# A change to a kernel

A Trainium2 kernel in raw Bass. Each change is traced through the code before it is run; then its result is given, and at the end why.

## The inputs

From the reference program:

~~~python
kernel_name = 'mk_xattn_seq_d4_seqx_r8_2e4dce'
~~~

The reference program's inputs, by name, type and shape:

~~~text
x: float32 [4, 256, 256]
ctx_2048: float32 [4, 256, 256]
mask_BxS2_bf1: bool [4, 256]
L0_xattn_ln1_w: float32 [256]
L0_xattn_ln1_b: float32 [256]
L0_xattn_ln2_w: float32 [256]
L0_xattn_ln2_b: float32 [256]
L0_xattn_maa_x: float32 [256]
L0_xattn_maa_w1: float32 [256, 160]
L0_xattn_maa_w2: float32 [5, 32, 256]
L0_xattn_maa_stack: float32 [5, 256]
L0_xattn_time_decay: float32 [256]
L0_xattn_decay_w1: float32 [256, 64]
L0_xattn_decay_w2: float32 [64, 256]
L0_xattn_faaaa: float32 [32, 8]
L0_xattn_Wr: float32 [256, 256]
L0_xattn_Wk: float32 [256, 256]
L0_xattn_Wv: float32 [256, 256]
L0_xattn_Wg: float32 [256, 256]
L0_xattn_Wo: float32 [256, 256]
L0_xattn_gn_w: float32 [256]
L0_xattn_gn_b: float32 [256]
L0_xattn_ffn_maa_k: float32 [256]
L0_xattn_ffn_maa_r: float32 [256]
L0_xattn_ffn_Wk: float32 [256, 256]
L0_xattn_ffn_Wr: float32 [256, 256]
L0_xattn_ffn_Wv: float32 [256, 256]
L1_xattn_Wq: float32 [256, 256]
L1_xattn_Wk: float32 [256, 256]
L1_xattn_Wv: float32 [256, 256]
L1_xattn_Wo: float32 [256, 256]
L1_xattn_ln_gamma: float32 [256]
L1_xattn_ln_beta: float32 [256]
L1_xattn_gate: float32 [1]
L2_xattn_ln1_w: float32 [256]
L2_xattn_ln1_b: float32 [256]
L2_xattn_ln2_w: float32 [256]
L2_xattn_ln2_b: float32 [256]
L2_xattn_maa_x: float32 [256]
L2_xattn_maa_w1: float32 [256, 160]
L2_xattn_maa_w2: float32 [5, 32, 256]
L2_xattn_maa_stack: float32 [5, 256]
L2_xattn_time_decay: float32 [256]
L2_xattn_decay_w1: float32 [256, 64]
L2_xattn_decay_w2: float32 [64, 256]
L2_xattn_faaaa: float32 [32, 8]
L2_xattn_Wr: float32 [256, 256]
L2_xattn_Wk: float32 [256, 256]
L2_xattn_Wv: float32 [256, 256]
L2_xattn_Wg: float32 [256, 256]
L2_xattn_Wo: float32 [256, 256]
L2_xattn_gn_w: float32 [256]
L2_xattn_gn_b: float32 [256]
L2_xattn_ffn_maa_k: float32 [256]
L2_xattn_ffn_maa_r: float32 [256]
L2_xattn_ffn_Wk: float32 [256, 256]
L2_xattn_ffn_Wr: float32 [256, 256]
L2_xattn_ffn_Wv: float32 [256, 256]
L3_xattn_ln1_scale: float32 [256]
L3_xattn_ln1_offset: float32 [256]
L3_xattn_wq1: float32 [256, 2048]
L3_xattn_bq1: float32 [2048]
L3_xattn_wk1: float32 [256, 2048]
L3_xattn_bk1: float32 [2048]
L3_xattn_wv1: float32 [256, 2048]
L3_xattn_bv1: float32 [2048]
L3_xattn_wo1: float32 [2048, 256]
L3_xattn_bo1: float32 [256]
L3_xattn_bias_k1: float32 [1, 1, 16, 128]
L3_xattn_bias_v1: float32 [1, 1, 16, 128]
L3_xattn_ln2_scale: float32 [256]
L3_xattn_ln2_offset: float32 [256]
L3_xattn_wq2: float32 [256, 2048]
L3_xattn_bq2: float32 [2048]
L3_xattn_wk2: float32 [256, 2048]
L3_xattn_bk2: float32 [2048]
L3_xattn_wv2: float32 [256, 2048]
L3_xattn_bv2: float32 [2048]
L3_xattn_wo2: float32 [2048, 256]
L3_xattn_bo2: float32 [256]
L3_xattn_bias_k2: float32 [1, 1, 16, 128]
L3_xattn_bias_v2: float32 [1, 1, 16, 128]
L3_xattn_ln_mlp_scale: float32 [256]
L3_xattn_ln_mlp_offset: float32 [256]
L3_xattn_w_fc1: float32 [256, 1024]
L3_xattn_b_fc1: float32 [1024]
L3_xattn_w_fc2: float32 [1024, 256]
L3_xattn_b_fc2: float32 [256]
~~~

## The kernel

This version passes the check below. Parts that the changes do not touch are left out, as marked.

~~~python
from contextlib import ExitStack
import concourse.bass as bass
from concourse import mybir
F32 = mybir.dt.float32
F32R = mybir.dt.float32r
U8 = mybir.dt.uint8
ALU = mybir.AluOpType
ACT = mybir.ActivationFunctionType
AX_X = mybir.AxisListType.X
P = 128
B, T, E = 4, 256, 256
NTOK = B * T
C = E // P
TILES = NTOK // P
HALF = 512
S = 8
EPS = 1e-5
H1, D1 = 16, 16
HPC = P // D1
H3, D3 = 16, 128
KEYS = T + 2
F3 = 1024
FT = F3 // P
W1, W2, DW1, DW2 = 0, 2 * 256, 2 * 256 + 5 * 256, 2 * 256 + 5 * 256 + 2 * 128
WK, WV, WR, WG, WO, FK, FR, FV = (DW2 + 256 + 512 * i for i in range(8))
NW = FV + 512
LN1W, LN1B, LN2W, LN2B, MAAX, STACK, TD, GNW, GNB, FMK, FMR = 0, 2, 4, 6, 8, 10, 20, 22, 24, 26, 28
UCOL = 30
NV = UCOL + S
G1, B1, GATE, LN3, BFC1 = 0, 2, 4, 5, 17
BQ, BK, BIASK = (BFC1 + FT + 32 * i for i in range(3))
HMASK = BIASK + 32
NVA = HMASK + HPC
MOST_NEGATIVE = -3.0e38
MIX = [1, 0, 2, 3, 4]
POOL_K = 3
def build_program(nc, x_in, ctx_in, mask_in, prev_in, s0_in, const_in, wrk_in, vec_in, veca_in,
                  w1l_in, w3_in, wv_in, rows_in, bv_in, biasv_in, fc1_in, fc2_in, out):
    with ExitStack() as stack:
        def sem(name):
            return stack.enter_context(nc.semaphore(name))
        def sb(name, shape, dt=F32, where=stack):
            return where.enter_context(nc.sbuf_tensor(name, shape, dt))
        X = sb("X", [P, TILES, E])
        XNT = sb("XNT", [P, TILES, E])
        STAT = sb("STAT", [P, TILES, 6])
        MV = sb("MV", [P, TILES, 2])
        VE = sb("VE", [P, 3, TILES])
        CONST = sb("CONST", [P, 3, P])
        IDENT, CENTER, MEAN8 = CONST[:, 0, :], CONST[:, 1, :], CONST[:, 2, :]
        EPSC = sb("EPSC", [P, 1])
        VEC = sb("VEC", [P, 2, NV])
        VECA = sb("VECA", [P, NVA])
        PREV = sb("PREV", [P, 2, TILES])
# ... lines 55 to 62 left out
        CF = sb("CF", [P, T])
        with ExitStack() as scope:
            AR = sb("AR", [P, 14 * 2048 + 2056], F32, scope)
            WRK = sb("WRK", [P, NW], F32, scope)
        with ExitStack() as scope:
# ... lines 68 to 72 left out
            MASKB = sb("MASKB", [P, B * T], F32, scope)
            P1R = sb("P1R", [P, 4 * 2 * T], F32, scope)
            PT1 = sb("PT1", [P, 2, 2, T], F32, scope)
            VM = sb("VM", [P, 2, TILES, P], F32, scope)
            ZV = sb("ZV", [P, TILES, D1], F32, scope)
# ... lines 78 to 80 left out
            RI1 = sb("RI1", [P, 2, 2], F32, scope)
            GT = sb("GT", [P, 1], F32, scope)
            CARRY = sb("CARRY", [P, 1], F32, scope)
        P1 = P1R[:, :].rearrange("p (n k t) -> p n k t", n=4, k=2)
        XT1 = P1R[:, :].rearrange("p (c t) -> p c t", c=C)
        AOT = XT1
        with ExitStack() as scope:
            HF = sb("HF", [P, C, NTOK], F32, scope)
            Hh = sb("Hh", [P, C, NTOK], F32R, scope)
            Hl = sb("Hl", [P, C, NTOK], F32R, scope)
            WQK = sb("WQK", [P, 2, E], F32, scope)
# ... lines 92 to 106 left out
            HB = sb("HB", [P, 2, 3], F32, scope)
            BV = sb("BV", [P, 2 * D3], F32, scope)
# ... lines 109 to 117 left out
            PB = sb("PB", [P, TILES, 32], F32, scope)
            PBT = sb("PBT", [32, NTOK], F32, scope)
            BVD = sb("BVD", [P, H3, 32], F32, scope)
            WAUX = sb("WAUX", [32, E], F32, scope)
        WOALL = KV1[:, :, :].rearrange("p k (h e) -> p (k h) e", e=E)
# ... lines 123 to 127 left out
        def slot(i, n=1):
            return AR[:, i * 2048:(i + n) * 2048]
        def fm(i):
            return slot(i).rearrange("p (a t) -> p a t", a=8)
        XN = AR[:, 14 * 2048:14 * 2048 + 2056].rearrange("p (a t) -> p a t", a=8)
        SX = fm(1)
        X5 = [fm(2), fm(3), fm(4)]
        KT, VT, RT, WT = (fm(i) for i in (5, 6, 7, 8))
        KS, VS, RS, WS = (fm(i) for i in (9, 10, 11, 12))
        M1 = slot(11).rearrange("p (m t) -> p m t", m=2)
        DT = slot(13)[:, 0:NTOK]
        TH = fm(0)
        G2 = fm(13)
        RK, T1 = fm(4), fm(1)
        AK = [fm(2), fm(3)]
        MK = [fm(8), fm(0)]
        SS = [AR[:, 5 * 2048 + 2056 * i:5 * 2048 + 2056 * (i + 1)].rearrange("p (d t) -> p d t", d=S)
              for i in (0, 1)]
        AS, ATT, SQ, SD, YT = (fm(i) for i in (4, 9, 10, 11, 12))
        XK, XR, KK, KK2, RR, FT1 = (fm(i) for i in (2, 3, 4, 5, 6, 7))
        CRAW = slot(9).rearrange("p (m d) -> p m d", m=TILES)
        AT = fm(12)
        banks = [stack.enter_context(nc.psum_tensor(f"bank{i}", [P, 512], F32)) for i in range(8)]
# ... lines 151 to 175 left out
        xt_ready, q1_proj, q1_hi, q1_lo, km_hi, km_lo, vm_clear, vm_ready = (
            sem(n) for n in ("xt_ready", "q1_proj", "q1_hi", "q1_lo", "km_hi", "km_lo", "vm_clear", "vm_ready"))
        sc_ready, sc_masked, sc_max, p1_ready, p1_inv, p1_scaled, p1_turned, pt_out, pv_done = (
            sem(n) for n in ("sc_ready", "sc_masked", "sc_max", "p1_ready", "p1_inv", "p1_scaled", "p1_turned",
                             "pt_out", "pv_done"))
        ao_turned, out1_ready = sem("ao_turned"), sem("out1_ready")
# ... lines 182 to 201 left out
        def lnw(li, col, c):
            return VEC[:, li, col + c:col + c + 1]
# ... lines 204 to 217 left out
        def ln_act(act, n):
            act.wait_ge(ln_var, n + 1)
            nc.scalar.activation(VE[:, 1, :], VE[:, 0, :], ACT.Sqrt).then_inc(ln_root, 1)
        def turn(pe, src, c, hf):
            for k in range(4):
                last = nc.tensor.transpose(banks[2 * c + hf][:, k * P:(k + 1) * P],
                                           src[:, 4 * hf + k, c * P:(c + 1) * P], IDENT)
            last.then_inc(turned, 1)
        def ln_turn(pe, n):
            for hf in range(2):
                pe.wait_ge(ln_rows, TILES * n + 4 * hf + 4)
                for c in range(C):
                    turn(pe, XNT, c, hf)
        TURN_ORDER = [(c, hf) for hf in range(2) for c in range(C)]
        def g_par(j):
            return j % 2
        PRODUCT_BANKS = (3, 5, 6, 7)
        PROJ = [[("v", 1), ("qk", 4)], [("v", 2), ("qk", 5)], [("v", 3), ("qk", 6)], [("qk", 7)], [("qk", 8)],
                [("qk", 9)], [("qk", 10)], [("v", 4), ("qk", 11)]]
        PROLOGUE = [("qk", 0), ("qk", 1), ("v", 0), ("qk", 2), ("qk", 3)]
        def slots(case):
            return [[x for x in PROJ[s] if case != "last" or s < 4]
                    + ([("o", s - 3)] if case != "first" or s >= 3 else []) for s in range(8)]
        def flat(case):
            return [x for y in slots(case) for x in y]
        def earlier(line):
            step = {"qk": 8, "v": 4, "o": 8}
            return [(k, n - step[k]) for k, n in line]
        def products(case, s):
# ... lines 247 to 249 left out
            elif case == "end":
                at, before = len(PROLOGUE + flat("first") + flat("last")), flat("last")[-4:]
                line = todo = [("o", 5), ("o", 6), ("o", 7)]
            else:
                at = len(PROLOGUE) + (0 if case == "first" else len(flat("first")))
                before = PROLOGUE[-4:] if case == "first" else earlier(flat("steady")[-4:])
                line, todo = flat(case), slots(case)[s]
                k = sum(len(y) for y in slots(case)[:s])
                return [(*x, PRODUCT_BANKS[(at + k + m) % 4], (before + line)[k + m]) for m, x in enumerate(todo)]
            return [(*x, PRODUCT_BANKS[(at + m) % 4], (before + line)[m]) for m, x in enumerate(todo)]
        def wait_taken(eng, I, product):
            if product is not None:
                kind, n = product
                if kind == "qk":
                    eng.wait_ge(qk_lo, 8 * I + n + 1)
                elif kind == "v":
                    eng.wait_ge(v_added, 4 * I + n + 1)
                else:
                    eng.wait_ge(o_added, 8 * I + n + 1)
        def attention_pairs(eng, a, pair):
            pair(8 * a, "first")
            with eng.Fori(8 * a + 1, 8 * a + 7) as i:
                pair(i, "steady")
            pair(8 * a + 7, "last")
        def lagged(case, s, lag):
            return not (case == "first" and s < lag)
        @block.sync
        def _(sp):
# ... lines 278 to 284 left out
            def to_scan(src, dst, name):
                for b in range(B):
                    for c in range(C):
                        p0 = 32 * b + 16 * c
                        sp.dma_start(dst[p0:p0 + 16, :, :], src[:, 4 * c + b, :]).then_inc(moved[name], 16)
            def rwkv_moves(li):
                for n, (src, dst, name) in enumerate(((WT, WS, "w"), (KT, KS, "k"), (VT, VS, "v"),
                                                      (RT, RS, "r"))):
                    if name == "w":
                        sp.wait_ge(decay_e, 4 * (li + 1))
                    else:
                        sp.wait_ge(proj_out, 18 * li + 2 + 4 * (n + 1))
                    to_scan(src, dst, name)
# ... lines 298 to 307 left out
            def load_qk(H):
                sp.dma_start(WQK[:, :, :], w3_in[bass.ds(H, 1), :, 0:2, :].rearrange("o p w e -> p (o w) e")
                             ).then_inc(ld_wqk, 16)
            def load_wo(H):
                sp.dma_start(WO3[:, :], w3_in[bass.ds(H, 1), :, 2, :].rearrange("o p e -> p (o e)")).then_inc(ld_wo3, 16)
            def load_wv(I):
                sp.dma_start(WV3[:, :, :], wv_in[bass.ds(I, 1), :, :, :].rearrange("o p c e -> p (o c) e")
                             ).then_inc(ld_wv, 16)
            def load_bv(I):
                sp.dma_start(BV[:, :], bv_in[bass.ds(I, 1), :].to_broadcast([P, 2 * D3])).then_inc(ld_bv, 16)
            def load_aux(a):
                sp.dma_start(WOALL, w3_in[H3 * a:H3 * (a + 1), :, 2, :].rearrange("h p e -> p h e")).then_inc(ld_wo, 16)
                sp.dma_start(BVD[:, :, :], biasv_in[a]).then_inc(ld_aux, 16)
                sp.wait_ge(waux_out, a + 1)
                sp.dma_start(WAUX[16:17, :], rows_in[a:a + 1, :]).then_inc(ld_bo, 16)
# ... lines 323 to 372 left out
        def _(pe):
            def proj(bank, w, col, rhs, hf, m=0, stride=E):
                for c in range(C):
                    last = nc.tensor.matmul(banks[bank][:, :], w[:, col + stride * c + P * m:col + stride * c + P * m + P],
                                            rhs[:, 4 * c + 2 * hf:4 * c + 2 * hf + 2, :], start=(c == 0),
                                            stop=(c == C - 1))
                return last
            def rows(bank, w, rhs, pair):
                for k in range(2):
                    m = 2 * pair + k
                    for c in range(C):
                        last = nc.tensor.matmul(banks[bank][:, k * E:(k + 1) * E],
                                                rhs[:, 4 * c + m // 2, (m % 2) * P:(m % 2) * P + P],
                                                w[:, c * E:(c + 1) * E], start=(c == 0), stop=(c == C - 1))
                return last
# ... lines 388 to 402 left out
            def rwkv(li, n_ln, xs):
# ... lines 404 to 410 left out
                def mix(n):
                    j = MIX[n]
                    for q in range(4):
                        c, hf = q // 2, q % 2
                        if n:
                            pe.wait_ge(mix_scaled, 20 * li + 4 * n + q - 3)
                        nc.tensor.matmul(banks[q][:, :], WRK[:, W2 + 256 * j + P * c:W2 + 256 * j + P * c + P],
                                         M1[:, j // 4, hf * HALF:(hf + 1) * HALF], start=True,
                                         stop=True).then_inc(mix_ready, 1)
                def project(n, col):
                    pe.wait_ge(x5_ready, 20 * li + 4 * (n + 1))
                    for q in range(4):
                        if n == 1:
                            pe.wait_ge(decay_e, 4 * li + q + 1)
                        else:
                            pe.wait_ge(proj_out, 18 * li + 2 + 4 * (n - 1) + q + 1)
                        proj(4 + q, WRK, col, X5[n % 3], q % 2, q // 2).then_inc(proj_ready, 1)
# ... lines 428 to 444 left out
                for k in range(9):
                    for q in range(4):
                        if k == 0:
                            pe.wait_ge(bonus_ready, li + 1)
                            src = T1
                        else:
                            pe.wait_ge(read_out, 8 * li + k)
                            src = MK[(k - 1) % 2]
# ... lines 453 to 482 left out
            def unit_scores(i, j, c):
                g, h, b = 8 * i + j, 2 * i + j // 4, j % 4
                if b in (0, 2):
                    pe.wait_ge(km_lo, 2 * h + 1 + b // 2)
                if not (isinstance(i, int) and g < 2):
                    pe.wait_ge(sc_max, g - 1)
                for tt in range(2):
                    qs = slice((2 * b + tt) * P, (2 * b + tt) * P + P)
                    ks = slice(b * T, (b + 1) * T)
                    for n, (q, k) in enumerate(((Q1h, KMh), (Q1h, KMl), (Q1l, KMh))):
                        last = nc.tensor.matmul(banks[g_par(j)][:, tt * T:(tt + 1) * T], q[:, c, qs],
                                                k[:, (j // 4) % 2, ks], start=(n == 0), stop=(n == 2))
                last.then_inc(sc_ready, 1)
            def unit_turn(i, j):
                g = 8 * i + j
                pe.wait_ge(p1_scaled, g + 1)
                if not (isinstance(g, int) and g < 2):
                    pe.wait_ge(pt_out, g - 1)
                for ss in range(2):
                    for tt in range(2):
                        last = nc.tensor.transpose(banks[2 + g_par(j)][:, ss * T + tt * P:ss * T + (tt + 1) * P],
                                                   P1[:, j % 4, tt, ss * P:(ss + 1) * P], IDENT)
                last.then_inc(p1_turned, 1)
            def unit_values(i, j, c):
                g, h, b = 8 * i + j, 2 * i + j // 4, j % 4
                first = isinstance(h, int) and h % HPC == 0
                if b == 0:
                    pe.wait_ge(vm_ready, 2 * h + 2)
                pe.wait_ge(pt_out, g + 1)
                for ss in range(2):
                    last = nc.tensor.matmul(banks[4 + 2 * c + b // 2][:, (b % 2) * T:(b % 2 + 1) * T],
                                            VM[:, (j // 4) % 2, 2 * b + ss, :],
                                            PT1[:, g_par(j), ss, :], start=(first and ss == 0), stop=(ss == 1),
                                            skip_group_check=True)
                last.then_inc(pv_done, 1)
            def audio():
                pe.wait_ge(x_sum, 8)
                for c, hf in TURN_ORDER:
                    turn(pe, X, c, hf)
                pe.wait_ge(xt_ready, 4)
                for q in range(4):
                    proj(4 + q, W1L[:, 0, :, :].rearrange("p c e -> p (c e)"), 0,
                         XT1[:, :, :].rearrange("p c (b t) -> p (c b) t", b=B), q % 2, q // 2).then_inc(q1_proj, 1)
                pe.wait_ge(q1_lo, 4)
                def body(i, c):
                    c_before = 0 if isinstance(i, int) and i == 4 else c
                    for j in range(8):
                        unit_scores(i, j, c)
                        if not (isinstance(i, int) and 8 * i + j < 2):
                            unit_turn(i, j - 2)
                        if not (isinstance(i, int) and 8 * i + j < 3):
                            unit_values(i, j - 3, c_before if j < 3 else c)
                for c in range(C):
                    body(4 * c, c)
                    with pe.Fori(4 * c + 1, 4 * c + 4) as i:
                        body(i, c)
                unit_turn(8, -2)
                unit_values(8, -3, 1)
                unit_turn(8, -1)
                unit_values(8, -2, 1)
                unit_values(8, -1, 1)
                pe.wait_ge(ao_turned, 4)
                for pair in range(4):
                    rows(pair, W1L[:, 3, :, :].rearrange("p c e -> p (c e)"),
                         AOT[:, :, :].rearrange("p c (b t) -> p (c b) t", b=B), pair).then_inc(out1_ready, 1)
            context()
            rwkv(0, 1, 0)
            audio()
            rwkv(1, 3, 12)
            def three(out_, lh, ll, rh, rl, first, last):
                nc.tensor.matmul(out_, lh, rh, start=first, stop=False)
                nc.tensor.matmul(out_, lh, rl, start=False, stop=False)
                return nc.tensor.matmul(out_, ll, rh, start=False, stop=last)
            def product(I, kind, n, bank, before):
                wait_taken(pe, I, before)
                if kind == "qk":
                    pr, hf, w = (n // 4) % 2, (n // 2) % 2, n % 2
                    pe.wait_ge(wqk_lo, 2 * I + n // 4 + 1)
                    rh, rl = ((Hh, Hl), (CTh, CTl))[w]
                    for c in range(C):
                        cs, ts = slice(c * D3, (c + 1) * D3), slice(hf * HALF, (hf + 1) * HALF)
                        last = three(banks[bank][:, :], WQKh[:, pr, w, cs], WQKl[:, pr, w, cs], rh[:, c, ts],
                                     rl[:, c, ts], c == 0, c == C - 1)
                    last.then_inc(qk_full, 1)
                elif kind == "v":
                    pe.wait_ge(wv_lo, I + n // 4 + 1)
                    for k in range(2):
                        for c in range(C):
                            ts = slice((2 * (n % 4) + k) * P, (2 * (n % 4) + k + 1) * P)
                            last = three(banks[bank][:, k * 2 * D3:(k + 1) * 2 * D3], CTh[:, c, ts], CTl[:, c, ts],
                                         WVh[:, c, :], WVl[:, c, :], c == 0, c == C - 1)
                    last.then_inc(v_full, 1)
                else:
                    pr = (n // 4) % 2
                    pe.wait_ge(c3_lo, 8 * I + n + 1)
# ... lines 578 to 583 left out
            def scores3(I, s):
                par, b, G = s // 4, s % 4, 8 * I + s
                pe.wait_ge(qk_lo, 8 * I + 4 * par + 2 * (b // 2) + 2)
                pe.wait_ge(key_lo, 2 * I + par + 1)
                for tt in range(2):
                    if not (isinstance(G, int) and G < 1):
                        pe.wait_ge(p3_ready, 2 * G - 1 + tt)
                    ts = slice((2 * b + tt) * P, (2 * b + tt + 1) * P)
                    three(banks[tt][:, 0:KEYS], Q3h[:, par, ts], Q3l[:, par, ts], K3h[:, par, b, :],
                          K3l[:, par, b, :], True, True).then_inc(s3_ready, 1)
            def turn3(I, s):
                G = 8 * I + s
                pe.wait_ge(p3_scaled, 2 * G + 2)
                if not (isinstance(G, int) and G < 1):
                    pe.wait_ge(pt3_lo, G)
                for ss in range(2):
                    for tt in range(2):
                        last = nc.tensor.transpose(banks[2][:, ss * T + tt * P:ss * T + (tt + 1) * P],
                                                   P3[:, s % 2, tt, ss * P:(ss + 1) * P], IDENT)
                last.then_inc(p3_turned, 1)
            def values3(I, s):
                G, b, ds_ = 8 * I + s, s % 4, slice((s // 4 % 2) * D3, (s // 4 % 2 + 1) * D3)
                pe.wait_ge(pt3_lo, G + 1)
                pe.wait_ge(v_lo, 4 * I + (b + 1 if s >= 0 else b - 3))
                if not (isinstance(G, int) and G < 1):
                    pe.wait_ge(c3_lo, G)
                for ss in range(2):
                    m = 2 * b + ss
                    last = three(banks[4][:, 0:T], V3h[:, m, ds_], V3l[:, m, ds_],
                                 PT3h[:, s % 2, ss, :], PT3l[:, s % 2, ss, :], ss == 0, ss == 1)
                last.then_inc(c3_ready, 1)
            def pair(I, case):
# ... lines 616 to 630 left out
            def bias_products(a):
                pe.wait_ge(ld_wo, 16 * (a + 1))
                pe.wait_ge(ld_aux, 16 * (a + 1))
                for h in range(H3):
                    last = nc.tensor.matmul(banks[4][0:32, 0:E], BVD[:, h, :], WOALL[:, h, :], start=(h == 0),
                                            stop=(h == H3 - 1))
                last.then_inc(aux_ready, 1)
# ... lines 638 to 693 left out
        def _(act):
# ... lines 695 to 713 left out
            def shifted_rows(li, n_ln, n_turn, w, b, prev):
                ln_act(act, n_ln)
                nc.scalar.copy(XN[:, :, 0], PREV[:, prev, :]).then_inc(xn_ready, 1)
                for i, (c, hf) in enumerate(TURN_ORDER):
                    act.wait_ge(turned, 4 * n_turn + i + 1)
                    nc.scalar.activation(XN[:, 4 * c + 2 * hf:4 * c + 2 * hf + 2, 1:T + 1],
                                         banks[2 * c + hf][:, :].rearrange("p (b t) -> p b t", b=2), ACT.Identity,
                                         scale=lnw(li, w, c), bias=lnw(li, b, c)).then_inc(xn_ready, 1)
            def take(q, dst, func=ACT.Copy, sem_=None, **kw):
                c, hf = q // 2, q % 2
                return nc.scalar.activation(dst[:, 4 * c + 2 * hf:4 * c + 2 * hf + 2, :],
                                            banks[4 + q][:, :].rearrange("p (b t) -> p b t", b=2), func, **kw)
            def rwkv(li, n_ln, n_turn):
# ... lines 727 to 749 left out
                for k in range(S):
                    if k >= 2:
                        act.wait_ge(read_out, 8 * li + k - 1)
                    else:
                        act.wait_ge(moved["v" if k else "k"], 128 * (li + 1))
                        act.wait_ge(moved["r"], 128 * (li + 1))
                    nc.scalar.copy(SS[k % 2][:, :, 0], S0[:, S * k:S * k + S]).then_inc(state0, 1)
# ... lines 757 to 774 left out
                    sl = slice(4 * c + 2 * hf, 4 * c + 2 * hf + 2)
                    nc.scalar.activation(KK2[:, sl, :], KK[:, sl, :], ACT.Square).then_inc(fk_sq, 1)
                for pair in range(4):
                    act.wait_ge(fr_ready, 4 * li + pair + 1)
                    nc.scalar.activation(RR[:, 2 * pair:2 * pair + 2, :],
                                         banks[pair][:, :].rearrange("p (b t) -> p b t", b=2), ACT.Tanh,
                                         scale=0.5).then_inc(fr_th, 1)
            def audio():
                for i, (c, hf) in enumerate(TURN_ORDER):
                    act.wait_ge(turned, 16 + i + 1)
                    nc.scalar.copy(XT1[:, c, hf * HALF:(hf + 1) * HALF], banks[2 * c + hf][:, :]).then_inc(xt_ready, 1)
                nc.scalar.activation(GT[:, :], VECA[:, GATE:GATE + 1], ACT.Tanh).then_inc(gate_done, 1)
                for q in range(4):
                    act.wait_ge(q1_proj, q + 1)
                    nc.scalar.copy(Q1h[:, q // 2, (q % 2) * HALF:(q % 2 + 1) * HALF], banks[4 + q][:, :]).then_inc(q1_hi, 1)
                def weights(i, j):
                    g = 8 * i + j
                    act.wait_ge(sc_max, g + 1)
                    for tt in range(2):
                        last = nc.scalar.activation(P1[:, j % 4, tt, :], P1[:, j % 4, tt, :], ACT.Exp,
                                                    scale=D1 ** -0.5, bias=NS1[:, g_par(j), tt:tt + 1],
                                                    accum_out=RS1[:, g_par(j), tt:tt + 1])
                    last.then_inc(p1_ready, 1)
                def take_turned(i, j):
                    g = 8 * i + j
                    act.wait_ge(p1_turned, g + 1)
                    if not (isinstance(g, int) and g < 2):
                        act.wait_ge(pv_done, g - 1)
                    nc.scalar.copy(PT1[:, g_par(j), :, :],
                                   banks[2 + g_par(j)][:, :].rearrange("p (s t) -> p s t", s=2)).then_inc(pt_out, 1)
                def body(i):
                    for j in range(8):
                        if not (isinstance(i, int) and 8 * i + j < 2):
                            take_turned(i, j - 2)
                        weights(i, j)
                body(0)
                with act.Fori(1, 8) as i:
                    body(i)
                take_turned(8, -2)
                take_turned(8, -1)
                for q in range(4):
                    act.wait_ge(pv_done, 4 * H1 - 2 + 2 * (q % 2) if q >= 2 else 2 * H1)
                    nc.scalar.copy(AOT[:, q // 2, (q % 2) * HALF:(q % 2 + 1) * HALF],
                                   banks[4 + q][:, :]).then_inc(ao_turned, 1)
            context()
            rwkv(0, 1, 2)
            audio()
            rwkv(1, 3, 5)
            def qk_high(H, par):
                act.wait_ge(ld_wqk, 16 * (H + 1))
                nc.scalar.copy(WQKh[:, par, :, :], WQK[:, :, :]).then_inc(wqk_hi, 1)
            def wo_high(H, par):
                act.wait_ge(ld_wo3, 16 * (H + 1))
                if not (isinstance(H, int) and H < 2):
                    act.wait_ge(o_full, 4 * H - 4)
                nc.scalar.copy(WOh[:, par, :], WO3[:, :]).then_inc(wo_hi, 1)
            def wv_high(I):
                act.wait_ge(ld_wv, 16 * (I + 1))
                nc.scalar.copy(WVh[:, :, :], WV3[:, :, :]).then_inc(wv_hi, 1)
            def key_bias(H, par):
                act.wait_ge(hb_ready, H + 1)
                nc.scalar.copy(K3h[:, par, :, T:KEYS],
                               HB[:, par, 2:3].unsqueeze(2).to_broadcast([P, B, 2])).then_inc(key_hi, 1)
            def take_high(I, kind, n, bank, before):
                if kind == "qk":
                    pr, hf = (n // 4) % 2, (n // 2) % 2
                    act.wait_ge(hb_ready, 2 * I + n // 4 + 1)
                    act.wait_ge(qk_full, 8 * I + n + 1)
                    if n % 2 == 0:
                        nc.scalar.activation(Q3h[:, pr, hf * HALF:(hf + 1) * HALF], banks[bank][:, :], ACT.Identity,
                                             bias=HB[:, pr, 0:1]).then_inc(qk_hi, 1)
                    else:
                        nc.scalar.activation(K3h[:, pr, 2 * hf:2 * hf + 2, 0:T],
                                             banks[bank][:, :].rearrange("p (b t) -> p b t", b=2), ACT.Identity,
# ... lines 849 to 853 left out
            def turned_high(I, s):
                act.wait_ge(p3_turned, 8 * I + s + 1)
                nc.scalar.copy(PT3h[:, s % 2, :, :],
                               banks[2][:, :].rearrange("p (s t) -> p s t", s=2)).then_inc(pt3_hi, 1)
            def weights3(I, s):
                G = 8 * I + s
                act.wait_ge(s3_shift, G + 1)
                if not (isinstance(G, int) and G < 2):
                    act.wait_ge(p3_bias, G - 1)
                    act.wait_ge(p3_turned, G - 1)
                for tt in range(2):
                    nc.scalar.activation(P3[:, s % 2, tt, 0:T + 1], banks[tt][:, 0:T + 1], ACT.Exp,
                                         scale=D3 ** -0.5, bias=NS3[:, s % 2, tt:tt + 1],
                                         accum_out=RS3[:, s % 2, tt:tt + 1]).then_inc(p3_ready, 1)
            def context_high(I, s):
                act.wait_ge(c3_ready, 8 * I + s + 1)
                nc.scalar.copy(C3h[:, (s // 4) % 2, (s % 4) * T:(s % 4 + 1) * T], banks[4][:, 0:T]).then_inc(c3_hi, 1)
            def pair(I, case):
                final = isinstance(I, int) and I == 15
                for s in range(8):
                    todo = [x for x in products(case, s) if x[0] != "o"]
# ... lines 875 to 881 left out
                    if lagged(case, s, 2):
                        context_high(I, s - 2)
                    if s == 0 and not final:
                        qk_high(2 * I + 2, 0)
                    if s == 4 and not final:
                        qk_high(2 * I + 3, 1)
                    if s % 4 == 1:
                        wo_high(2 * I + s // 4, s // 4)
                    if s == 1:
                        key_bias(2 * I + 1, 1)
                    if s == 5 and not final:
                        key_bias(2 * I + 2, 0)
                    if s == 3 and not final:
                        wv_high(I + 1)
            for a in range(2):
# ... lines 897 to 934 left out
        def _(dve):
            def context():
                nc.vector.memset(EPSC[:, :], EPS).then_inc(eps_set, 1)
                dve.wait_ge(ld_c, 16)
                ln_dve(dve, 0, CRAW)
                for i, (c, hf) in enumerate(TURN_ORDER):
                    dve.wait_ge(ct_hi, i + 1)
                    v = slice(hf * HALF, (hf + 1) * HALF)
                    nc.vector.tensor_tensor(CTl[:, c, v], banks[2 * c + hf][:, :], CTh[:, c, v].bitcast(F32),
                                            ALU.subtract).then_inc(ct_lo, 1)
            def add_rows(sem_, n0, first_bank):
                for pair in range(4):
                    dve.wait_ge(sem_, n0 + pair + 1)
                    nc.vector.tensor_tensor(X[:, 2 * pair:2 * pair + 2, :],
                                            banks[first_bank + pair][:, :].rearrange("p (m d) -> p m d", m=2),
                                            X[:, 2 * pair:2 * pair + 2, :], ALU.add).then_inc(x_sum, 1)
            def rwkv(li, n_ln, xs):
# ... lines 952 to 991 left out
                for k in range(S):
                    if k < S - POOL_K:
# ... lines 994 to 997 left out
                        dve.wait_ge(outer_dve, (S - POOL_K) * li + k + 1)
                    else:
                        dve.wait_ge(outer_pool, POOL_K * li + k - (S - POOL_K) + 1)
                    dve.wait_ge(state0, 8 * li + k + 1)
# ... lines 1002 to 1052 left out
            def audio():
# ... lines 1054 to 1067 left out
                def values_in(h, par, c):
                    if not (isinstance(h, int) and h < 2):
                        dve.wait_ge(pv_done, 4 * h - 4)
                    else:
                        dve.wait_ge(vm_clear, 2)
                    for value, k in ((ZV[:, :, :], (h - 2) % HPC if isinstance(h, int) else h - 2 - HPC * c),
                                     (V1[:, :, bass.ds(D1 * h, D1)], h - HPC * c)):
                        nc.vector.tensor_scalar(VM[:, par, :, bass.ds(D1 * k, D1)], value, 1.0, None,
                                                ALU.mult).then_inc(vm_ready, 1)
                def keys_high(h, par, c):
                    nc.vector.tensor_scalar(KMh[:, par, :], K1[:, c, :], VECA[:, bass.ds(HMASK + h - 8 * c, 1)],
                                            None, ALU.mult).then_inc(km_hi, 1)
                def keys_low(h, par, c, hf):
                    v = slice(hf * HALF, (hf + 1) * HALF)
                    dve.wait_ge(km_hi, h + 1)
                    nc.vector.scalar_tensor_tensor(KMl[:, par, v], K1[:, c, v],
                                                   VECA[:, bass.ds(HMASK + h - 8 * c, 1)],
                                                   KMh[:, par, v].bitcast(F32), ALU.mult,
                                                   ALU.subtract).then_inc(km_lo, 1)
                def body(i, c, c_next, last=False):
                    for j in range(8):
                        g, b = 8 * i + j, j % 4
                        dve.wait_ge(sc_ready, g + 1)
                        if not (isinstance(g, int) and g < 4):
                            dve.wait_ge(p1_turned, g - 3)
                        nc.vector.memset(CARRY[:, :], 0.0)
                        for tt in range(2):
                            nc.vector.tensor_tensor_reduce(P1[:, j % 4, tt, :],
                                                           banks[g_par(j)][:, tt * T:(tt + 1) * T],
                                                           MASKB[:, b * T:(b + 1) * T], 1.0, MOST_NEGATIVE,
                                                           ALU.add, ALU.max,
                                                           NM1[:, g_par(j), tt:tt + 1]).then_inc(sc_masked, 1)
                        dve.wait_ge(sc_masked, 2 * g + 2)
                        nc.vector.tensor_scalar(NS1[:, g_par(j), :], NM1[:, g_par(j), :], -D1 ** -0.5, None,
                                                ALU.mult).then_inc(sc_max, 1)
                        if b == 0:
                            values_in(2 * i + j // 4, j // 4, c)
                        if b and not (last and j > 4):
                            h, par, c_ = 2 * i + j // 4 + 1, (j // 4 + 1) % 2, c if j < 4 else c_next
                            if b == 1:
                                keys_high(h, par, c_)
                            else:
                                keys_low(h, par, c_, b - 2)
                        dve.wait_ge(p1_ready, g + 1)
                        nc.vector.reciprocal(RI1[:, g_par(j), :], RS1[:, g_par(j), :]).then_inc(p1_inv, 1)
                keys_high(0, 0, 0)
                keys_low(0, 0, 0, 0)
                keys_low(0, 0, 0, 1)
                for c in range(C):
                    body(4 * c, c, c)
                    with dve.Fori(4 * c + 1, 4 * c + 3) as i:
                        body(i, c, c)
                    body(4 * c + 3, c, 1, c == 1)
                dve.wait_ge(gate_done, 1)
                for pair in range(4):
                    dve.wait_ge(out1_ready, pair + 1)
                    nc.vector.scalar_tensor_tensor(X[:, 2 * pair:2 * pair + 2, :],
                                                   banks[pair][:, :].rearrange("p (m d) -> p m d", m=2),
                                                   GT[:, 0:1], X[:, 2 * pair:2 * pair + 2, :], ALU.mult,
                                                   ALU.add).then_inc(x_sum, 1)
                dve.wait_ge(x_sum, 12)
            context()
            dve.wait_ge(ld_x, 16)
            dve.wait_ge(ld_small, 80)
            dve.wait_ge(turned, 8)
            rwkv(0, 1, 0)
            audio()
            rwkv(1, 3, 12)
            def take_low(I, kind, n, bank, before):
                if kind == "qk":
                    pr, hf = (n // 4) % 2, (n // 2) % 2
                    dve.wait_ge(qk_hi, 8 * I + n + 1)
                    if n % 2 == 0:
                        v = slice(hf * HALF, (hf + 1) * HALF)
                        nc.vector.scalar_tensor_tensor(Q3l[:, pr, v], banks[bank][:, :],
                                                       HB[:, pr, 0:1],
                                                       Q3h[:, pr, v].bitcast(F32), ALU.add,
                                                       ALU.subtract).then_inc(qk_lo, 1)
                    else:
                        v = slice(2 * hf, 2 * hf + 2)
                        nc.vector.scalar_tensor_tensor(K3l[:, pr, v, 0:T],
# ... lines 1149 to 1152 left out
                elif kind == "v":
                    dve.wait_ge(v_full, 4 * I + n + 1)
                    dve.wait_ge(ld_bv, 16 * (I + n // 4 + 1))
                    if not (isinstance(I, int) and 4 * I + n < 2):
                        dve.wait_ge(v_lo, 4 * I + n - 1)
                    nc.vector.tensor_tensor(V3[:, n % 2, :, :],
                                            banks[bank][:, :].rearrange("p (m d) -> p m d", m=2),
                                            BV[:, :].unsqueeze(1).to_broadcast([P, 2, 2 * D3]),
                                            ALU.add).then_inc(v_added, 1)
                else:
                    v = slice(2 * (n % 4), 2 * (n % 4) + 2)
                    dve.wait_ge(o_full, 8 * I + n + 1)
                    nc.vector.tensor_tensor(X[:, v, :], banks[bank][:, :].rearrange("p (m d) -> p m d", m=2),
                                            X[:, v, :], ALU.add).then_inc(o_added, 1)
            def row_max(I, s):
                G = 8 * I + s
                for tt in range(2):
                    dve.wait_ge(s3_ready, 2 * G + tt + 1)
                    nc.vector.tensor_reduce(NM3[:, s % 2, tt:tt + 1], banks[tt][:, 0:T + 1], AX_X,
                                            ALU.max).then_inc(s3_max, 1)
                dve.wait_ge(s3_max, 2 * G + 2)
                nc.vector.tensor_scalar(NS3[:, s % 2, :], NM3[:, s % 2, :], -D3 ** -0.5, None,
                                        ALU.mult).then_inc(s3_shift, 1)
            def turned_low(I, s):
                dve.wait_ge(pt3_hi, 8 * I + s + 1)
                nc.vector.tensor_tensor(PT3l[:, s % 2, :, :],
                                        banks[2][:, :].rearrange("p (s t) -> p s t", s=2),
                                        PT3h[:, s % 2, :, :].bitcast(F32), ALU.subtract).then_inc(pt3_lo, 1)
            def invert(I, s):
                dve.wait_ge(p3_ready, 16 * I + 2 * s + 2)
                nc.vector.reciprocal(RI3[:, s % 2, :], RS3[:, s % 2, :]).then_inc(p3_inv, 1)
            def keep_bias(I, s, a):
                b, h = s % 4, 2 * I - 16 * a + s // 4
                dve.wait_ge(p3_scaled, 16 * I + 2 * s + 2)
                nc.vector.tensor_scalar(PB[:, 2 * b:2 * b + 2, bass.ds(h, 1)], P3[:, s % 2, :, T:T + 1], 1.0,
                                        None, ALU.mult).then_inc(p3_bias, 1)
            def context_low(I, s):
                pr, v = (s // 4) % 2, slice((s % 4) * T, (s % 4 + 1) * T)
                dve.wait_ge(c3_hi, 8 * I + s + 1)
                nc.vector.tensor_tensor(C3l[:, pr, v], banks[4][:, 0:T], C3h[:, pr, v].bitcast(F32),
                                        ALU.subtract).then_inc(c3_lo, 1)
            def head_biases(H, par):
                nc.vector.tensor_scalar(HB[:, par, :], VECA[:, BQ:HMASK].rearrange("p (w h) -> p w h", w=3)
                                        [:, :, bass.ds(H, 1)], 1.0, None, ALU.mult).then_inc(hb_ready, 1)
            def key_bias_low(H, par):
                dve.wait_ge(key_hi, H + 1)
                nc.vector.tensor_tensor(K3l[:, par, :, T:KEYS],
                                        HB[:, par, 2:3].unsqueeze(2).to_broadcast([P, B, 2]),
                                        K3h[:, par, :, T:KEYS].bitcast(F32), ALU.subtract).then_inc(key_lo, 1)
            for a in range(2):
                def pair(I, case):
                    final = isinstance(I, int) and I == 15
                    for s in range(8):
                        todo = [x for x in products(case, s) if x[0] != "o"]
# ... lines 1207 to 1209 left out
                        if lagged(case, s, 4):
                            n = s - 4
                            if s:
                                take_low(I, *[x for x in products(case, s - 1) if x[0] == "o"][0])
                            else:
                                take_low(I - 1, *[x for x in products("steady", 7) if x[0] == "o"][0])
                        if todo and todo[0][0] == "v":
# ... lines 1217 to 1224 left out
                        if lagged(case, s, 2):
                            context_low(I, s - 2)
                        if s == 0 and not final:
                            dve.wait_ge(qk_lo, 8 * I + 4)
                            dve.wait_ge(key_hi, 2 * I + 1)
                            dve.wait_ge(key_lo, 2 * I + 1)
                            head_biases(2 * I + 2, 0)
                        if s == 1:
                            dve.wait_ge(hb_ready, 2 * I + 2)
                            key_bias_low(2 * I + 1, 1)
                        if s == 4 and not final:
                            dve.wait_ge(qk_lo, 8 * I + 8)
                            dve.wait_ge(key_lo, 2 * I + 2)
                            head_biases(2 * I + 3, 1)
                        if s == 5 and not final:
                            dve.wait_ge(hb_ready, 2 * I + 3)
                            key_bias_low(2 * I + 2, 0)
# ... lines 1242 to 1283 left out
        def _(pool):
# ... lines 1285 to 1298 left out
            def audio():
                def scale(i, j):
                    pool.wait_ge(p1_inv, 8 * i + j + 1)
                    nc.gpsimd.tensor_tensor(P1[:, j % 4, :, :], P1[:, j % 4, :, :],
                                            RI1[:, g_par(j), :].unsqueeze(2).to_broadcast([P, 2, T]),
                                            ALU.mult).then_inc(p1_scaled, 1)
                with pool.Fori(0, 8) as i:
                    for j in range(8):
                        scale(i, j)
# ... lines 1308 to 1310 left out
            def qk_low(H, par):
                pool.wait_ge(wqk_hi, H + 1)
                nc.gpsimd.tensor_tensor(WQKl[:, par, :, :], WQK[:, :, :], WQKh[:, par, :, :].bitcast(F32),
                                        ALU.subtract).then_inc(wqk_lo, 1)
            def wo_low(H, par):
                pool.wait_ge(wo_hi, H + 1)
                nc.gpsimd.tensor_tensor(WOl[:, par, :], WO3[:, :], WOh[:, par, :].bitcast(F32),
                                        ALU.subtract).then_inc(wo_lo, 1)
            def wv_low(I):
                pool.wait_ge(wv_hi, I + 1)
                nc.gpsimd.tensor_tensor(WVl[:, :, :], WV3[:, :, :], WVh[:, :, :].bitcast(F32),
                                        ALU.subtract).then_inc(wv_lo, 1)
            def values_low(I, n):
                m = 2 * (n % 4)
                pool.wait_ge(v_hi, 4 * I + n + 1)
                nc.gpsimd.tensor_tensor(V3l[:, m:m + 2, :], V3[:, n % 2, :, :],
                                        V3h[:, m:m + 2, :].bitcast(F32), ALU.subtract).then_inc(v_lo, 1)
            def scale(I, s):
                pool.wait_ge(p3_inv, 8 * I + s + 1)
                for tt in range(2):
                    nc.gpsimd.tensor_tensor(P3[:, s % 2, tt, 0:T + 1], P3[:, s % 2, tt, 0:T + 1],
                                            RI3[:, s % 2, tt:tt + 1].to_broadcast([P, T + 1]),
                                            ALU.mult).then_inc(p3_scaled, 1)
            def pair(I, case):
                final = isinstance(I, int) and I == 15
                for s in range(8):
                    scale(I, s)
                    for x in products(case, s):
                        if x[0] == "v":
                            values_low(I, x[1])
                    if s == 0 and not final:
                        qk_low(2 * I + 2, 0)
                    if s == 4 and not final:
                        qk_low(2 * I + 3, 1)
                    if s % 4 == 1:
                        wo_low(2 * I + s // 4, s // 4)
                    if s == 3 and not final:
                        wv_low(I + 1)
            qk_low(0, 0)
# ... lines 1350 to 1354 left out
def kernel(**inputs):
# ... lines 1356 to 1359 left out
    def cols(v):
        return v.reshape(-1, P).T
    def wt(w):
        return w.reshape(C, P, -1).transpose(1, 0, 2).reshape(P, -1)
    def padded(w, shape):
        z = np.zeros(shape, np.float32)
        z[:w.shape[0], :w.shape[1]] = w
        return z
    def bias_columns(v):
        z = np.zeros((P, H3, 32), np.float32)
        for h in range(H3):
            z[:, h, h] = v[h]
        return z
    def rwkv_weights(p):
        w2 = np.zeros((P, 5, E), np.float32)
        for j in range(5):
            w2[32 * (j % 4):32 * (j % 4) + 32, j] = a[p + "maa_w2"][j]
        parts = [wt(padded(a[p + "maa_w1"], (E, 256))), w2.reshape(P, -1), wt(padded(a[p + "decay_w1"], (E, P))),
                 padded(a[p + "decay_w2"], (P, E))]
        parts += [wt(a[p + n].T) for n in ("Wk", "Wv", "Wr", "Wg", "Wo", "ffn_Wk", "ffn_Wr", "ffn_Wv")]
        return np.concatenate(parts, 1)
    def rwkv_vectors(p):
        parts = [cols(a[p + n]) for n in ("ln1_w", "ln1_b", "ln2_w", "ln2_b", "maa_x")]
        parts += [cols(a[p + "maa_stack"].reshape(-1))]
        parts += [cols(a[p + n]) for n in ("time_decay", "gn_w", "gn_b", "ffn_maa_k", "ffn_maa_r")]
        return np.concatenate(parts + [np.tile(a[p + "faaaa"], (B, 1))], 1)
    q = "L3_xattn_"
    head_of = np.arange(P)[:, None] // D1 == np.arange(HPC)[None, :]
    veca = [cols(a["L1_xattn_ln_gamma"]), cols(a["L1_xattn_ln_beta"]), np.tile(a["L1_xattn_gate"], (P, 1))]
# ... lines 1389 to 1416 left out
    for name in arrays:
        arrays[name] = np.ascontiguousarray(arrays[name])
        args.append(nc.dram_tensor(f"in_{name}", arrays[name].shape, mybir.dt.from_np(arrays[name].dtype),
                                   kind="ExternalInput").ap())
    args.append(nc.dram_tensor("out_x", (B, T, E), F32, kind="ExternalOutput").ap())
# ... lines 1422 to 1425 left out
~~~

## The check

Each version is built for the chip and then run in the instruction-level simulator with its race detector on. The run must end, and the outputs must be finite and agree with the reference within bounds. A version can fail by a data race, a semaphore race, a deadlock, NaN or inf, wrong values, a read of memory that it has not written, or a refusal by the build. The simulator fills memory that was never written with NaN and refuses most reads of bytes that still belong to an earlier tile.

## Change 1, to the kernel above

~~~diff
--- before.py
+++ after.py
@@ -512,7 +512,7 @@
                 for ss in range(2):
                     last = nc.tensor.matmul(banks[4 + 2 * c + b // 2][:, (b % 2) * T:(b % 2 + 1) * T],
                                             VM[:, (j // 4) % 2, 2 * b + ss, :],
-                                            PT1[:, g_par(j), ss, :], start=(first and ss == 0), stop=(ss == 1),
+                                            PT1[:, g_par(j), ss, :], start=(first and b % 2 == 0 and ss == 0), stop=(ss == 1),
                                             skip_group_check=True)
                 last.then_inc(pv_done, 1)
             def audio():
@@ -528,16 +528,16 @@
                     c_before = 0 if isinstance(i, int) and i == 4 else c
                     for j in range(8):
                         unit_scores(i, j, c)
+                        if not (isinstance(i, int) and 8 * i + j < 3):
+                            unit_values(i, j - 3, c_before if j < 3 else c)
                         if not (isinstance(i, int) and 8 * i + j < 2):
                             unit_turn(i, j - 2)
-                        if not (isinstance(i, int) and 8 * i + j < 3):
-                            unit_values(i, j - 3, c_before if j < 3 else c)
                 for c in range(C):
                     body(4 * c, c)
                     with pe.Fori(4 * c + 1, 4 * c + 4) as i:
                         body(i, c)
+                unit_values(8, -3, 1)
                 unit_turn(8, -2)
-                unit_values(8, -3, 1)
                 unit_turn(8, -1)
                 unit_values(8, -2, 1)
                 unit_values(8, -1, 1)
@@ -804,9 +804,9 @@
                                    banks[2 + g_par(j)][:, :].rearrange("p (s t) -> p s t", s=2)).then_inc(pt_out, 1)
                 def body(i):
                     for j in range(8):
+                        weights(i, j)
                         if not (isinstance(i, int) and 8 * i + j < 2):
                             take_turned(i, j - 2)
-                        weights(i, j)
                 body(0)
                 with act.Fori(1, 8) as i:
                     body(i)
@@ -1109,6 +1109,8 @@
                             else:
                                 keys_low(h, par, c_, b - 2)
                         dve.wait_ge(p1_ready, g + 1)
+                        if not (isinstance(g, int) and g < 2):
+                            dve.wait_ge(p1_scaled, g - 1)
                         nc.vector.reciprocal(RI1[:, g_par(j), :], RS1[:, g_par(j), :]).then_inc(p1_inv, 1)
                 keys_high(0, 0, 0)
                 keys_low(0, 0, 0, 0)
~~~

### Trace

1. The hunks in order.
 - `unit_values`: `start` gains `b % 2 == 0`; it touches PSUM banks 4 to 7.
 - PE `body`: `unit_values(j-3)` now precedes `unit_turn(j-2)`; this touches PT1, P1, VM, banks 2 to 7, `pt_out`, `p1_turned`, `pv_done`.
 - PE tail: values of -3 now precede turn of -2.
 - ACT `body`: `weights(i, j)` precedes `take_turned(i, j-2)`; this touches P1, RS1, NS1, PT1.
 - DVE: from g = 2, `dve.wait_ge(p1_scaled, g - 1)` precedes the reciprocal into RI1.

2. Start flags, c=0, h=0. At b=0, ss=0, start clears bank 4's written-bits over 2 KiB on all four quadrants and overwrites columns 0:256. At b=1 there is no start: do columns 256:512 add to the old Q1 projection? Their bits are clear, so ss=0 overwrites and ss=1 adds. The Trainium skill's PSUM page gives exactly this whole-bank zero region. b=2 and b=3 do the same in bank 5.

3. Next head, h=1, b=0: the bits of columns 0:256 remain set because b=1 no longer clears them, so head 0's sum is kept. The old flag cleared them at b=1, by that rule letting h=1 overwrite head 0 in even batches. Its pass means that this loss stayed inside the bounds or that the tool clears less; the printed lines do not show which. By the stated rule the new flag is the right one.

4. For c=1, i=4: the calls with j-3 = -3..-1 give h=7, c_before=0, no start. At j=3, h=8 is an int and b=0, so bank 6 starts; b=2 starts bank 7. Loop trips have a symbolic h, hence no start. `pe.wait_ge(q1_lo, 4)` precedes all of these writes.

5. Can the PE block at step g? Values(g-3) need `pt_out` g-2, which ACT gives at step g-1 after weights(g-1). That needs scores(g-1) and turn(g-3), both issued in PE step g-1, and `pv_done` g-4 from PE step g-2. At g=3: values(0) need `pt_out` 1, given at ACT step 2 after turn(0) of PE step 2. No cycle.

6. Does weights(g) before take(g-2) block? It needs `sc_max` g+1. DVE step g needs `sc_ready` g+1, `p1_turned` g-3 (PE step g-2) and, at b=0, `pv_done` g-4 from the same step. At g=32 these are 33, 29 and 28. All producers lie behind already issued PE work.

7. The new DVE wait at g needs scale(g-2). Pool needs only `p1_inv` g-1, given by DVE step g-2. At g=2 it is 1; at g=63 it is 62. It cannot block. It also closes the RI1 reuse, since the old protection ran through take(g-2) before weights(g) and is gone.

8. RS1 has the same lost chain: weights(g) writes `RS1[:, g_par(j)]`, read by reciprocal(g-2). ACT waits on `sc_max` g+1, incremented by a DVE instruction queued after that reciprocal. VectorE's queue is strict FIFO and, by the vector page of the Trainium skill, the next op does not start until the pipe empties; a write-after-read is closed when the later op has completed. The skill's warning concerns same-engine read-after-write, and this DVE pair has no such dependence.

9. NS1: DVE step g overwrites what weights(g-2) read; DVE waited `p1_ready` g-1 in step g-2. P1 slot j%4: `p1_turned` g-3 covers turn(g-4). Both waits remain.

10. PT1: take(g) waits `pv_done` g-1, meaning values(g-2) have read the slot. Banks 2 and 3: turn(g) waits `pt_out` g-1, so take(g-2) has emptied the bank. Score banks: scores(g) wait `sc_max` g-1. Each guard moved with its function. VM reuse at head h waits `pv_done` 4h-4, finishing head h-2.

11. Tail: values(61) wait `pt_out` 62, given by ACT step 63 after turn(61) of PE step 63. Turns 62 and 63 wait 61 and 62. Take(62) waits `pv_done` 61, take(63) waits 62, which values(61) supplies. Values 62 and 63 follow. AOT aliases P1R, but its copies follow take(63), hence the last turn; q=2 and q=3 wait 62 and 64.

12. Parts of DVE `audio` are left out (ZV and `q1_lo` setup among them); none is altered. Operands, shapes and sizes do not change.

13. No cycle or unordered reuse was found. The riskiest access is RS1 written by weights(g), closed by `act.wait_ge(sc_max, g + 1)` behind the FIFO reciprocal; next comes the odd-b overwrite, closed by the even-b start. The forecast is a pass.

Verdict before the run: it passes the check (chance of passing: 85 in 100).

### Result

The version passed the check.

## Why change 1 passed

A near version failed with a data race:

~~~text
RaceCondition: Single-core race (core 0)
WRITE(RI1) without proper synchronization with prior op READ(RI1) which is Pool instruction #29, but this WRITE is only synchronized with Pool instructions through #28.
Prior Instruction I-9108 :  PL TensorTensor wait:S[p1_inv]>=R[Pool_tmp_9105] out=[dt.float32@P1R_set:[[2048, 128], [1, 512]]] in=[dt.float32@P1R_set:[[2048, 128], [1, 512]], dt.float32@RI1_set:[[4, 128], [1, 2], [0, 256]]] op=AluOpType.mult  update:S[p1_scaled]++1
Current Instruction I-6345 : DVE Reciprocal wait:S[p1_ready]>=3 out=[dt.float32@RI1_set:[[4, 128], [1, 2]]] in=[dt.float32@RS1_set:[[4, 128], [1, 2]]]  update:S[p1_inv]++1
~~~

From that version to this one:

~~~diff
--- before.py
+++ after.py
@@ -1110,4 +1110,6 @@
                                 keys_low(h, par, c_, b - 2)
                         dve.wait_ge(p1_ready, g + 1)
+                        if not (isinstance(g, int) and g < 2):
+                            dve.wait_ge(p1_scaled, g - 1)
                         nc.vector.reciprocal(RI1[:, g_par(j), :], RS1[:, g_par(j), :]).then_inc(p1_inv, 1)
                 keys_high(0, 0, 0)
~~~

The riskiest place is the reuse of RI1. `weights(i, j)` now stands before `take_turned(i, j-2)` on ACT. In the kernel before the change, `p1_ready` g+1 came after take(g-2), which waits `p1_turned` g-1. Turn(g-2) in turn waits `p1_scaled` g-1, so Pool had read the RI1 slot that reciprocal(g) overwrites. After the swap, only take(g-3) precedes weights(g), and this proves `p1_scaled` g-2, one scale short.

The near version has the swap but lacks `dve.wait_ge(p1_scaled, g - 1)`. Its message names this pair: the Reciprocal with `wait:S[p1_ready]>=3` is g=2, writing RI1 slot 0. Pool instruction #29 is the scale that reads RI1, by the count scale(0), while the write is ordered only through #28. The added line waits for `p1_scaled` 1 there and 62 at g=63. It cannot block, since scale(g-2) needs only `p1_inv` g-1, given two DVE steps earlier.

The deciding rule, as the message states it, is that a write needs synchronization with the prior read of the same bytes on another engine; the code supplies the semaphore chain. The moved `unit_values` and `unit_turn` calls keep their own waits, and the even-b `start` follows the whole-bank clearing of the PSUM page.

The trace in hindsight. The forecast was right. Step 7 decided it: it named the lost path through take(g-2) and the wait that replaces it, with 1 at g=2 and 62 at g=63, both correct on recount. Step 8 is false where it says "the next op does not start until the pipe empties" without limit: the vector page adds that a next op that is not held starts earlier. Its RS1 ordering therefore rests on in-order VectorE work before `sc_max`, which the simulator run accepted; no run on a chip is shown. Step 3's doubt about the old flag and head 0 is not settled by this pass, and the printed message does not speak of it. Step 12 rests on left-out lines.

To carry over. When a consumer is moved behind a producer on one queue, list each buffer whose reuse was ordered only through the old sequence, and count whether the remaining semaphore values still cover the last reader, as with RI1 and `p1_scaled` g-1 here.
